# A change to a kernel

A Trainium2 kernel in Tile for eight cores. Each change is traced through the code before it is run; then its result is given, and at the end why.

## The inputs

From the reference program:

~~~python
kernel_name = 'mk_flamingo_gated_d1_seqx_r8_52c833'
~~~

The reference program's inputs, by name, type and shape, before any split over the cores:

~~~text
x: bfloat16 [64, 64, 256]
ctx_512: bfloat16 [64, 64, 64]
g_xattn: bfloat16 [1]
g_ffn: bfloat16 [1]
L0_xattn_Wq: bfloat16 [256, 256]
L0_xattn_Wkv_expand: bfloat16 [512, 64]
L0_xattn_Wout: bfloat16 [256, 256]
L0_ffn_W_up: bfloat16 [1024, 256]
L0_ffn_b_up: bfloat16 [1024]
L0_ffn_W_down: bfloat16 [128, 1024]
L0_ffn_b_down: bfloat16 [128]
L0_ffn_W_q: bfloat16 [1024, 128]
L0_ffn_keys: bfloat16 [8, 45, 2, 64]
L0_ffn_down_embed: bfloat16 [2048, 128]
L0_ffn_up_embed: bfloat16 [2048, 256]
~~~

## The kernel

This version passes the check below.

~~~python
import concourse.bass as bass
import concourse.tile as tile
from concourse import mybir
BF = mybir.dt.bfloat16
F16 = mybir.dt.float16
F32 = mybir.dt.float32
I32 = mybir.dt.int32
U16 = mybir.dt.uint16
A = mybir.AluOpType
AF = mybir.ActivationFunctionType
X = mybir.AxisListType.X
NT = 4
NK = 45
WIDE = (0,1,2,3)
NWARM = 22
def input_shard_spec():
    ax = ("core_a", "core_b", "hbm")
    return {"x": (ax, None, None), "ctx_512": (ax, None, None)}
def kernel(tc, ins, outs):
    nc = tc.nc
    V, S, P, T = nc.vector, nc.scalar, nc.gpsimd, nc.tensor
    x = ins["x"][:].rearrange("b s d -> (b s) d")
    ctx = ins["ctx_512"][:].rearrange("b s d -> (b s) d")
    of = outs[0][:].rearrange("b s d -> (b s) d").rearrange("(r t p) d -> p r t d", r=8, t=NT)
    PS = bass.MemoryType.PSUM
    with tc.tile_pool(name="w", bufs=1) as w, \
         tc.tile_pool(name="act", bufs=2) as act, \
         tc.tile_pool(name="psS", bufs=1, space=PS) as pS, \
         tc.tile_pool(name="psA", bufs=1, space=PS) as pA, \
         tc.tile_pool(name="psB", bufs=2, space=PS) as pB, \
         tc.tile_pool(name="psR", bufs=2, space=PS) as pR:
        x_sb = w.tile([128, NT, 256], BF, name="x_sb")
        ctx_sb = w.tile([128, NT, 64], BF, name="ctx_sb")
        wq = w.tile([128, 2, 256], BF, name="wq")
        wkv = w.tile([128, 4, 64], BF, name="wkv")
        wo = w.tile([128, 2, 256], BF, name="wo")
        wup = w.tile([128, 8, 256], BF, name="wup")
        wdn = w.tile([128, 1024], BF, name="wdn")
        wrq = w.tile([128, 8, 128], BF, name="wrq")
        keys = w.tile([120, 3, 128], BF, name="keys")
        de = w.tile([128, 16, 128], BF, name="de")
        ue = w.tile([128, 16, 256], BF, name="ue")
        bb = w.tile([128, 9 * 128], BF, name="bb")
        gg = w.tile([128, 2], BF, name="gg")
        xr = x.rearrange("(t p) d -> p t d", p=128)
        nc.sync.dma_start(out=x_sb[:, 0:2], in_=xr[:, 0:2])
        nc.sync.dma_start(out=x_sb[:, 2:4], in_=xr[:, 2:4])
        nc.scalar.dma_start(out=ctx_sb[:], in_=ctx.rearrange("(t p) d -> p t d", p=128))
        nc.sync.dma_start(out=wq[:], in_=ins["L0_xattn_Wq"][:].rearrange("(c p) i -> p c i", p=128))
        nc.scalar.dma_start(out=wkv[:], in_=ins["L0_xattn_Wkv_expand"][:].rearrange("(c p) i -> p c i", p=128))
        nc.sync.dma_start(out=wo[:], in_=ins["L0_xattn_Wout"][:].rearrange("(c p) i -> p c i", p=128))
        nc.sync.dma_start(out=gg[:, 0:1], in_=ins["g_xattn"][:].unsqueeze(0).to_broadcast([128, 1]))
        nc.sync.dma_start(out=gg[:, 1:2], in_=ins["g_ffn"][:].unsqueeze(0).to_broadcast([128, 1]))
        V.memset(bb[:], 0.0)
        nc.sync.dma_start(out=wup[:], in_=ins["L0_ffn_W_up"][:].rearrange("(c p) i -> p c i", p=128))
        nc.sync.dma_start(out=bb[0:1, 0:1024], in_=ins["L0_ffn_b_up"][:].unsqueeze(0))
        nc.sync.dma_start(out=bb[0:1, 1024:1152], in_=ins["L0_ffn_b_down"][:].unsqueeze(0))
        nc.sync.dma_start(out=wdn[:], in_=ins["L0_ffn_W_down"][:])
        nc.sync.dma_start(out=keys[:], in_=ins["L0_ffn_keys"][:].rearrange("h k p n -> (h k) (p n)").rearrange("(c r) n -> r c n", r=120))
        wqr = ins["L0_ffn_W_q"][:].rearrange("(p2 h n) d -> p2 n h d", p2=2, h=8)
        nc.sync.dma_start(out=wrq[0:64, :, :], in_=wqr[0])
        nc.sync.dma_start(out=wrq[64:128, :, :], in_=wqr[1])
        nc.sync.dma_start(out=de[:], in_=ins["L0_ffn_down_embed"][:].rearrange("(p c) d -> p c d", p=128))
        uer = ins["L0_ffn_up_embed"][:].rearrange("(a h b) d -> h a b d", h=2, b=16)
        for h in range(2):
            nc.sync.dma_start(out=ue[64 * h:64 * h + 64], in_=uer[h])
        zz = w.tile([128, 256], BF, name="zz")
        V.memset(zz[:], 0.0)
        wps = pS.tile([128, 1024], F32, name="wps", tag="s")
        for _ in range(NWARM):
            T.matmul(wps[:, 0:256], lhsT=zz[:, 0:128], rhs=zz[:, 0:256], start=True, stop=True)
        idb = w.tile([128, 128], BF, name="idb")
        idh = w.tile([128, 128], F16, name="idh")
        warm = w.tile([128, 1], F32, name="warm")
        V.memset(warm[:], 0.0)
        S.activation(out=warm[:], in_=warm[:], func=AF.Exp)
        mhalf = w.tile([128, 1], F32, name="mhalf")
        V.memset(mhalf[:], -0.5)
        for d in (idb, idh):
            V.memset(d[:], 0.0)
            P.affine_select(out=d[:], in_=d[:], compare_op=A.not_equal, fill=1.0, base=0, pattern=[[-1, 128]], channel_multiplier=1)
        hm = w.tile([128, 4], F32, name="hm")
        V.memset(hm[:], 0.25)
        for h in range(2):
            s = hm[64 * h:64 * h + 64]
            P.affine_select(out=s, in_=s, pattern=[[-16, 4]], compare_op=A.is_ge, fill=0.0, base=0, channel_multiplier=1)
            P.affine_select(out=s, in_=s, pattern=[[16, 4]], compare_op=A.is_ge, fill=0.0, base=15, channel_multiplier=-1)
        cb1 = w.tile([128, 64], BF, name="cb1")
        V.memset(cb1[:], 0.0)
        for h in range(2):
            P.affine_select(out=cb1[64 * h:64 * h + 64], in_=cb1[64 * h:64 * h + 64],
                            pattern=[[-1, 64]], compare_op=A.is_ge, fill=-1e30, base=0, channel_multiplier=1)
        cbias = w.tile([128, 8, 64], BF, name="cbias")
        V.tensor_copy(out=cbias[:], in_=cb1[:].unsqueeze(1).to_broadcast([128, 8, 64]))
        ex = w.tile([128, 16, 64], BF, name="ex")
        V.memset(ex[:], 0.0)
        P.affine_select(out=ex[:], in_=ex[:], compare_op=A.not_equal, fill=1.0, base=0, pattern=[[-1, 16], [0, 64]], channel_multiplier=1)
        ones = w.tile([128, 128], BF, name="ones")
        V.memset(ones[:], 1.0)
        vb = w.tile([128, 8, 8, 34], BF, name="vb")
        V.memset(vb[:], 0.0)
        V.memset(vb[0:64, :, :, 16:17], 1.0)
        V.memset(vb[64:128, :, :, 33:34], 1.0)
        kio = w.tile([128, 8, NK], I32, name="kio")
        P.iota(kio[:], pattern=[[0, 8], [1, NK]], base=0, channel_multiplier=0)
        io64i = w.tile([128, 64, 2], I32, name="io64i")
        P.iota(io64i[:], pattern=[[1, 64], [0, 2]], base=0, channel_multiplier=0)
        io64 = w.tile([128, 64, 2], F16, name="io64")
        P.tensor_copy(out=io64[:], in_=io64i[:])
        iowi = w.tile([128, 2, 64, 2], I32, name="iowi")
        P.iota(iowi[:], pattern=[[1, 2], [2, 64], [0, 2]], base=0, channel_multiplier=0)
        iow = w.tile([128, 128, 2], F16, name="iow")
        P.tensor_copy(out=iow[:].rearrange("p (h a) two -> p h a two", h=2), in_=iowi[:])
        flip = [0]
        import itertools
        pools = itertools.cycle([pR])
        def evac(o, i, scale=None):
            flip[0] ^= 1
            if flip[0]:
                S.copy(out=o, in_=i) if scale is None else S.mul(out=o, in_=i, mul=scale)
            else:
                V.tensor_copy(out=o, in_=i) if scale is None else V.tensor_scalar(out=o, in0=i, scalar1=scale, scalar2=None, op0=A.mult)
        def transposes(dst, srcs, kp=128, scale=None, per=8, pool=None):
            m = srcs[0].shape[0]
            for i0 in range(0, len(srcs), per):
                k = min(per, len(srcs) - i0)
                pt = (pool or pR).tile([128, 1024], BF, name="pt", tag="b")
                for i in range(k):
                    T.transpose(pt[0:kp, i * m:(i + 1) * m], srcs[i0 + i], idb[0:m, 0:m])
                evac(dst(i0, k), pt[0:kp, 0:k * m].rearrange("p (k m) -> p k m", k=k), scale)
        flat = lambda t, m=128: (lambda i0, k: t[:, i0 * m:(i0 + k) * m].rearrange("p (k m) -> p k m", k=k))
        def stats(srcs, tag):
            n = len(srcs)
            mv = act.tile([128, n, 2], F32, name="mv" + tag, tag="mv" + tag, bufs=4)
            for i, src in enumerate(srcs):
                st = act.tile([128, V.BN_STATS_DIM], F32, name="st", tag="st", bufs=4)
                V.bn_stats(out=st[:], in_=src)
                V.bn_aggr(out=mv[:, i, :], in_=st[:])
            rs = act.tile([128, 2, n], F32, name="rs" + tag, tag="rs" + tag, bufs=4)
            V.tensor_scalar(out=rs[:, 0, :], in0=mv[:, :, 1], scalar1=1e-5, scalar2=None, op0=A.add)
            P.tensor_tensor(out=rs[:, 1, :], in0=rs[:, 0, :], in1=mhalf[:].to_broadcast([128, n]), op=A.pow)
            return [(mv[:, i, 0:1], rs[:, 1, i:i + 1]) for i in range(n)]
        def normalize(dst, src, mr):
            V.tensor_scalar(out=dst, in0=src, scalar1=mr[0], scalar2=mr[1], op0=A.subtract, op1=A.mult)
        x1 = w.tile([128, NT, 256], F32, name="x1")
        tg = w.tile([128, 2], F32, name="tg")
        S.activation(out=tg[:], in_=gg[:], func=AF.Tanh)
        tgh = w.tile([128, 1], F32, name="tgh")
        S.mul(out=tgh[:], in_=tg[:, 1:2], mul=0.5)
        ctxT = w.tile([64, 512], BF, name="ctxT")
        transposes(flat(ctxT), [ctx_sb[:, t, :] for t in range(NT)], kp=64)
        wkvT = w.tile([64, 512], BF, name="wkvT")
        transposes(flat(wkvT), [wkv[:, c, :] for c in range(4)], kp=64)
        wqT = w.tile([128, 2 * 256], BF, name="wqT")
        transposes(flat(wqT), [wq[:, co, ci * 128:(ci + 1) * 128] for ci in range(2) for co in range(2)])
        mr = stats([x_sb[:, t, :] for t in range(NT)], "a")
        xn_ = w.tile([128, NT, 256], BF, name="xn_")
        xnT = w.tile([128, 2, 512], BF, name="xnT")
        for h in range(2):
            pt = pB.tile([128, 2, 2, 128], BF, name="ptx", tag="b")
            for t in (2 * h, 2 * h + 1):
                normalize(xn_[:, t, :], x_sb[:, t, :], mr[t])
                for c in range(2):
                    T.transpose(pt[:, c, t % 2, :], xn_[:, t, c * 128:(c + 1) * 128], idb[:])
            (S.copy if h == 0 else V.tensor_copy)(out=xnT[:, :, 256 * h:256 * h + 256], in_=pt[:].rearrange("p c t q -> p c (t q)"))
        pk = pS.tile([128, 2, 512], F32, name="pk", tag="s")
        for co in range(2):
            T.matmul(pk[:, co], lhsT=wkvT[:, co * 128:(co + 1) * 128], rhs=ctxT[:], start=True, stop=True)
        kt = w.tile([128, 2, 512], BF, name="kt")
        S.copy(out=kt[:, 0], in_=pk[:, 0])
        V.tensor_copy(out=kt[:, 1], in_=pk[:, 1])
        kp = w.tile([128, 4, 2, 512], BF, name="kp")
        for h, eng in ((0, V), (1, P)):
            for j in range(4):
                eng.tensor_scalar(out=kp[:, j, :, 256 * h:256 * h + 256], in0=kt[:, :, 256 * h:256 * h + 256], scalar1=hm[:, j:j + 1], scalar2=None, op0=A.mult)
        pq = pA.tile([128, 2, 512], F32, name="pq", tag="a")
        qT = w.tile([128, 2, 512], BF, name="qT")
        for h in range(2):
            hs = slice(256 * h, 256 * h + 256)
            for co in range(2):
                for ci in range(2):
                    T.matmul(pq[:, co, hs], lhsT=wqT[:, ci * 256 + co * 128: ci * 256 + co * 128 + 128], rhs=xnT[:, ci, hs], start=ci == 0, stop=ci == 1)
            (S.copy if h == 0 else V.tensor_copy)(out=qT[:, :, hs], in_=pq[:, :, hs])
        nms = [w.tile([128, 128], BF, name=f"nm{i}") for i in range(2)]
        for n in nms:
            V.memset(n[:], 0.0)
        woT = w.tile([128, 2 * 256], BF, name="woT")
        def make_v():
            vw = wkvT[:, 256:512].rearrange("l (j two d) -> l two j d", two=2, d=16)
            for h in range(2):
                pv = pR.tile([128, 4, 8, 16], F32, name="pv", tag="b")
                for b in range(4):
                    t0 = (h * 4 + b) * 64
                    for d in range(2):
                        T.matmul(pv[64 * d:64 * d + 64, b], lhsT=ctxT[:, t0:t0 + 64], rhs=vw[:, d], start=True, stop=True)
                S.copy(out=vb[0:64, 4 * h:4 * h + 4, :, 0:16], in_=pv[0:64])
                V.tensor_copy(out=vb[64:128, 4 * h:4 * h + 4, :, 17:33], in_=pv[64:128])
            transposes(flat(woT), [wo[:, co, ci * 128:(ci + 1) * 128] for ci in range(2) for co in range(2)], scale=tg[:, 0:1])
        mr2, aoTs = {}, {}
        def attention(ts):
            ps, pe, pT, po, ao, aoT, nmT = {}, {}, {}, {}, {}, {}, {}
            for t in ts:
                pool, tag = ((pS, "s"), (pA, "a"))[t % 2]
                ps[t] = pool.tile([128, 2, 2, 4, 64], F32, name="ps", tag=tag)
                for rg in range(2):
                    T.matmul(ps[t][:, rg], lhsT=idb[:], rhs=cbias[:], start=True, stop=False, skip_group_check=True)
                for b in range(2):
                    t0 = t * 128 + 64 * b
                    for co in range(2):
                        for rg in range(2):
                            T.matmul(ps[t][64 * b:64 * b + 64, rg, co], lhsT=qT[64 * rg:64 * rg + 64, co, t0:t0 + 64],
                                     rhs=kp[64 * rg:64 * rg + 64, :, co, t0:t0 + 64], start=False, stop=True, skip_group_check=True)
            if ts[0] == 0:
                make_v()
            for t in ts:
                psf = ps[t][:].rearrange("p r c j k -> p (r c j) k")
                nm = nms[t % 2]
                for rg in range(2):
                    V.tensor_reduce(out=nm[:, 8 * rg:8 * rg + 8], in_=psf[:, 8 * rg:8 * rg + 8], axis=X, op=A.max, negate=True)
                pnm = pB.tile([128, 128], F32, name="pnm", tag="b")
                T.matmul(pnm[:], lhsT=nm[:], rhs=idb[:], start=True, stop=True)
                nmT[t] = act.tile([128, 128], BF, name="nmT", tag="nmT")
                S.copy(out=nmT[t][:], in_=pnm[:])
            for t in ts:
                psf = ps[t][:].rearrange("p r c j k -> p (r c j) k")
                pe[t] = act.tile([128, 16, 64], BF, name="pe", tag="pe")
                for rg in range(2):
                    T.matmul(ps[t][:, rg], lhsT=nmT[t][:], rhs=ex[:, 8 * rg:8 * rg + 8, :], start=False, stop=True, skip_group_check=True)
                    S.activation(out=pe[t][:, 8 * rg:8 * rg + 8], in_=psf[:, 8 * rg:8 * rg + 8], func=AF.Exp)
            for t in ts:
                pt = pB.tile([128, 8, 128], BF, name="pt", tag="b")
                pef = pe[t][:].rearrange("p (i two) k -> p i (two k)", two=2)
                pT[t] = act.tile([128, 8, 128], BF, name="pT", tag="pT")
                for i in range(8):
                    T.transpose(pt[:, i, :], pef[:, i, :], idb[:])
                for h in range(2):
                    (V.tensor_copy if t < 2 and h == 0 else S.copy)(out=pT[t][:, 4 * h:4 * h + 4], in_=pt[:, 4 * h:4 * h + 4])
            for t in ts:
                po[t] = pB.tile([128, 8, 2, 17], F32, name="po", tag="b")
                for i in range(8):
                    rg, co, jj = i // 4, (i // 2) % 2, i % 2
                    hp = co * 4 + rg * 2 + jj
                    for b in range(2):
                        T.matmul(po[t][64 * b:64 * b + 64, hp], lhsT=pT[t][:, i, 64 * b:64 * b + 64], rhs=vb[:, t * 2 + b, hp, :], start=True, stop=True)
                rsum = act.tile([128, 8, 2, 1], F32, name="rsum", tag="rsum")
                V.reciprocal(out=rsum[:], in_=po[t][:, :, :, 16:17])
                ao[t] = act.tile([128, 8, 2, 16], BF, name="ao", tag="ao")
                V.tensor_tensor(out=ao[t][:], in0=po[t][:, :, :, 0:16], in1=rsum[:].to_broadcast([128, 8, 2, 16]), op=A.mult)
            for t in ts:
                aof = ao[t][:].rearrange("p a b c -> p (a b c)")
                pt2 = pB.tile([128, 2, 128], BF, name="pt2", tag="b")
                for c in range(2):
                    T.transpose(pt2[:, c, :], aof[:, c * 128:(c + 1) * 128], idb[:])
                aoT[t] = aoTs[t] = act.tile([128, 2, 128], BF, name="aoT", tag="aoT", bufs=4)
                S.copy(out=aoT[t][:], in_=pt2[:])
            for t in ts:
                pw = pB.tile([128, 256], F32, name="pw", tag="b")
                T.matmul(pw[:], lhsT=idb[:], rhs=x_sb[:, t, :], start=True, stop=False)
                for c in range(2):
                    T.matmul(pw[:], lhsT=aoT[t][:, c, :], rhs=woT[:, c * 256:(c + 1) * 256], start=False, stop=c == 1)
                S.copy(out=x1[:, t, :], in_=pw[:])
                mr2[t] = stats([pw[:]], "b")[0]
        wupT = w.tile([128, 2 * 1024], F16, name="wupT")
        wdnT = w.tile([128, 8 * 128], F16, name="wdnT")
        deT = w.tile([128, 2048], F16, name="deT")
        keysT = w.tile([128, 360], BF, name="keysT")
        mk = w.tile([128, 720], F16, name="mk")
        def weights_a():
            transposes(flat(wupT), [wup[:, c, ci * 128:(ci + 1) * 128] for ci in range(2) for c in range(8)], per=4)
            transposes(flat(wdnT), [wdn[:, c * 128:(c + 1) * 128] for c in range(8)], scale=0.5, per=4)
        def weights_b():
            transposes(flat(keysT, 120), [keys[:, c, :] for c in range(3)])
            for p2 in range(2):
                pm = pR.tile([128, 8, NK], F32, name="pm", tag="b")
                for h in range(8):
                    T.matmul(pm[:, h, :], lhsT=wrq[64 * p2:64 * p2 + 64, h, :], rhs=keysT[64 * p2:64 * p2 + 64, h * NK:(h + 1) * NK], start=True, stop=True)
                evac(mk[:, p2 * 360:(p2 + 1) * 360], pm[:].rearrange("p h k -> p (h k)"))
            dv = deT[:].rearrange("d (p c) -> d c p", c=16)
            transposes(lambda i0, k: dv[:, i0:i0 + k, :], [de[:, c, :] for c in range(16)], per=4)
        xnT2 = w.tile([128, 2, 512], F16, name="xnT2")
        h1 = w.tile([128, 8, 512], F16, name="h1")
        hT = w.tile([128, 512], F16, name="hT")
        send = w.tile([128, NT, 256], BF, name="send")
        every = w.tile([128, NT, 8, 256], BF, name="every")
        def ffn_in(t):
            ts = slice(t * 128, (t + 1) * 128)
            xn = act.tile([128, 256], F16, name="xn", tag="xnh")
            normalize(xn[:], x1[:, t, :], mr2[t])
            pl = pR if t < 2 else pB
            pt = pl.tile([128, 2, 128], F16, name="pt", tag="b")
            for c in range(2):
                T.transpose(pt[:, c, :], xn[:, c * 128:(c + 1) * 128], idh[:])
            S.copy(out=xnT2[:, :, ts], in_=pt[:])
            for c4 in range(2):
                pu = pl.tile([128, 4, 128], F32, name="pu", tag="b")
                for k in range(4):
                    c = c4 * 4 + k
                    T.matmul(pu[:, k], lhsT=bb[:, c * 128:(c + 1) * 128], rhs=ones[:], start=True, stop=False)
                    for ci in range(2):
                        T.matmul(pu[:, k], lhsT=wupT[:, ci * 1024 + c * 128: ci * 1024 + c * 128 + 128], rhs=xnT2[:, ci, ts], start=False, stop=ci == 1)
                th = act.tile([128, 4, 128], F32, name="th", tag="th")
                S.activation(out=th[:], in_=pu[:], func=AF.Tanh, scale=0.5)
                V.scalar_tensor_tensor(out=h1[:, c4 * 4:c4 * 4 + 4, ts], in0=th[:], scalar=1.0, in1=pu[:], op0=A.add, op1=A.mult)
            ph = pl.tile([128, 128], F32, name="ph", tag="b")
            T.matmul(ph[:], lhsT=bb[:, 1024:1152], rhs=ones[:], start=True, stop=False)
            for c in range(8):
                T.matmul(ph[:], lhsT=wdnT[:, c * 128:(c + 1) * 128], rhs=h1[:, c, ts], start=False, stop=c == 7)
            S.copy(out=hT[:, ts], in_=ph[:])
        pr = lambda ap: ap.rearrange("p (t two) -> p t two", two=2)
        def ffn_retrieve(t):
            lh = hT[:, t * 128:(t + 1) * 128]
            pk = act.tile([128, 16, NK], I32, name="spk", tag="spk")
            pss = pS.tile([128, 2, 512], F32, name="pss", tag="s")
            for p2 in range(2):
                T.matmul(pss[:, p2, 0:360], lhsT=lh, rhs=mk[:, p2 * 360:(p2 + 1) * 360], start=True, stop=True)
                V.scalar_tensor_tensor(out=pk[:, p2 * 8:p2 * 8 + 8, :].rearrange("p h k -> p (h k)"), in0=pss[:, p2, 0:360].bitcast(I32), scalar=-64, in1=kio[:].rearrange("p h k -> p (h k)"), op0=A.bitwise_and, op1=A.bitwise_or)
            top = act.tile([128, 16, 8], F32, name="top", tag="top")
            for i in range(16):
                V.max(out=top[:, i, :], in_=pk[:, i, :].bitcast(F32))
            zs = act.tile([128, 2048], F16, name="zs", tag="zs", bufs=2)
            for c2 in range(2):
                pzz = pS.tile([128, 2, 512], F32, name="pzz", tag="s")
                for c in range(2):
                    T.matmul(pzz[:, c], lhsT=lh, rhs=deT[:, (c2 * 2 + c) * 512:(c2 * 2 + c + 1) * 512], start=True, stop=True)
                S.copy(out=zs[:, c2 * 1024:(c2 + 1) * 1024], in_=pzz[:].rearrange("p a b -> p (a b)"))
            ki = act.tile([128, 16, 8], I32, name="ki", tag="ki")
            V.tensor_scalar(out=ki[:], in0=top[:].bitcast(I32), scalar1=63, scalar2=None, op0=A.bitwise_and)
            dd = act.tile([128, 16, 8], F32, name="dd", tag="dd")
            V.tensor_tensor(out=dd[:], in0=top[:], in1=top[:, :, 0:1].to_broadcast([128, 16, 8]), op=A.subtract)
            kx = ki[:, 0:8, :]
            ky = ki[:, 8:16, :]
            dx, dy = dd[:, 0:8, :], dd[:, 8:16, :]
            cs = act.tile([128, 8, 20], F32, name="cs", tag="cs")
            ci_ = act.tile([128, 8, 20], I32, name="ci_", tag="ci_")
            V.tensor_scalar(out=cs[:, :, 0:8], in0=dy, scalar1=-1.0, scalar2=None, op0=A.add)
            V.tensor_scalar(out=cs[:, :, 8:15], in0=dx[:, :, 1:8], scalar1=-1.0, scalar2=None, op0=A.add)
            V.scalar_tensor_tensor(out=cs[:, :, 15:18], in0=dy[:, :, 1:4], scalar=-1.0, in1=dx[:, :, 1:2].to_broadcast([128, 8, 3]), op0=A.add, op1=A.add)
            V.scalar_tensor_tensor(out=cs[:, :, 18:20], in0=dx[:, :, 2:4], scalar=-1.0, in1=dy[:, :, 1:2].to_broadcast([128, 8, 2]), op0=A.add, op1=A.add)
            for o, i, n in (((0, 8), (0, 1), (0, 8)), ((8, 15), (1, 8), (0, 1)), ((15, 18), (1, 2), (1, 4)), ((18, 20), (2, 4), (1, 2))):
                sz = [128, 8, o[1] - o[0]]
                V.scalar_tensor_tensor(out=ci_[:, :, o[0]:o[1]], in0=kx[:, :, i[0]:i[1]].to_broadcast(sz), scalar=float(NK), in1=ky[:, :, n[0]:n[1]].to_broadcast(sz), op0=A.mult, op1=A.add)
            V.scalar_tensor_tensor(out=ci_[:], in0=cs[:].bitcast(I32), scalar=-2048, in1=ci_[:], op0=A.bitwise_and, op1=A.bitwise_or)
            top2 = act.tile([128, 8, 8], F32, name="top2", tag="top2", bufs=4)
            for h in range(8):
                V.max(out=top2[:, h, :], in_=ci_[:, h, :].bitcast(F32))
            lo = top2[:].bitcast(U16).rearrange("p h (k two) -> p (h k) two", two=2)[:, :, 0]
            idx = act.tile([128, 65], U16, name="idx", tag="idx", bufs=4)
            V.memset(idx[:, 64:65], 0)
            V.tensor_scalar(out=idx[:, 0:64], in0=lo, scalar1=2047, scalar2=None, op0=A.bitwise_and)
            z16 = act.tile([128, 65 * 16], F16, name="z16", tag="z16", bufs=4)
            for k in range(2):
                P.indirect_copy(out=z16[:, k * 512:k * 512 + 528], data=zs[:], idxs=idx[:, k * 32:k * 32 + 33], i_know_this_is_slow=True)
            return z16, idx, top2
        def ffn_onehot(t, z16, idx, top2):
            ab = act.tile([128, 2, 64], U16, name="ab", tag="ab")
            V.tensor_scalar(out=ab[:, 0], in0=idx[:, 0:64], scalar1=4 if t in WIDE else 5, scalar2=None, op0=A.logical_shift_right)
            V.tensor_scalar(out=ab[:, 1], in0=idx[:, 0:64], scalar1=15 if t in WIDE else 31, scalar2=None, op0=A.bitwise_and)
            wab = act.tile([128, 3, 64], F16, name="wab", tag="wab", bufs=3)
            S.copy(out=wab[:, 1:3, :], in_=ab[:])
            ew = act.tile([128, 8, 8], F32, name="ew", tag="ew")
            S.activation(out=ew[:], in_=top2[:], func=AF.Exp)
            sm = act.tile([128, 8], F32, name="sm", tag="sm")
            V.tensor_reduce(out=sm[:], in_=ew[:], axis=X, op=A.add)
            V.reciprocal(out=sm[:], in_=sm[:])
            V.tensor_tensor(out=wab[:, 0, :].rearrange("p (h k) -> p h k", h=8), in0=ew[:], in1=sm[:].unsqueeze(2).to_broadcast([128, 8, 8]), op=A.mult)
            ptw = pR.tile([128, 3, 64], F32, name="ptw", tag="b")
            for s in (1, 2, 0):
                for b in range(2):
                    T.matmul(ptw[64 * b:64 * b + 64, s, :], lhsT=wab[:, s, :], rhs=idh[:, 64 * b:64 * b + 64], start=True, stop=True)
            trs = act.tile([128, 3, 64], F16, name="trs", tag="trs", bufs=3)
            S.copy(out=trs[:], in_=ptw[:])
            na, nb, tg_, io = (128, 16, "w", iow) if t in WIDE else (64, 32, "", io64)
            ox = act.tile([128, 32, na, 2], BF, name="ox", tag="ox" + tg_, bufs=2)
            V.tensor_tensor(out=ox[:], in0=pr(trs[:, 1, :]).unsqueeze(2).to_broadcast([128, 32, na, 2]), in1=io[:].unsqueeze(1).to_broadcast([128, 32, na, 2]), op=A.is_equal)
            oe = act.tile([128, 32, nb, 2], BF, name="oe", tag="oe" + tg_, bufs=2)
            V.tensor_tensor(out=oe[:], in0=pr(trs[:, 2, :]).unsqueeze(2).to_broadcast([128, 32, nb, 2]), in1=io64[:, 0:nb].unsqueeze(1).to_broadcast([128, 32, nb, 2]), op=A.is_equal)
            return z16, trs, ox, oe
        def ffn_weigh(t, z16, trs, ox, oe):
            ptz = pR.tile([128, 64], F32, name="ptz", tag="b")
            for q in range(16):
                for k in range(2):
                    for b in range(2):
                        r0 = 64 * b + 32 * k
                        T.matmul(ptz[r0:r0 + 32, q::16], lhsT=z16[:, k * 512 + q:k * 512 + 512:16], rhs=idh[:, 64 * b + q:64 * b + 64:16], start=True, stop=True, tile_position=(0, r0))
            zw = act.tile([128, 64], F32, name="zw", tag="zw")
            V.tensor_tensor(out=zw[:], in0=ptz[:], in1=trs[:, 0, :], op=A.mult)
            en = act.tile([128, 64], F32, name="en", tag="en")
            S.activation(out=en[:], in_=zw[:], func=AF.Tanh, scale=0.5)
            cT = act.tile([128, 64], BF, name="cT", tag="cT", bufs=3)
            V.scalar_tensor_tensor(out=cT[:], in0=en[:], scalar=1.0, in1=zw[:], op0=A.add, op1=A.mult)
            nb = 16 if t in WIDE else 32
            oy = act.tile([128, 32, nb, 2], BF, name="oy", tag="oyw" if t in WIDE else "oy")
            for eng, c in ((V, 0), (V if t in WIDE else P, 1)):
                eng.tensor_tensor(out=oy[:, c * 16:c * 16 + 16], in0=oe[:, c * 16:c * 16 + 16], in1=pr(cT[:])[:, c * 16:c * 16 + 16].unsqueeze(2).to_broadcast([128, 16, nb, 2]), op=A.mult)
            return ox, oy
        def ffn_out(t, ox, oy):
            asb = act.tile([128, 16, 128], BF, name="asb", tag="asb")
            for c in range(2):
                if c == 0:
                    pa = pA.tile([128, 2, 32, 16], F32, name="pa", tag="a")
                    pas = [pa[:, 0], pa[:, 1]]
                else:
                    pas = [pB.tile([128, 32, 16], F32, name="pa1", tag="b")[:] for _ in range(2)]
                for s in range(32):
                    q = c * 32 + s
                    if t in WIDE:
                        for b in range(2):
                            T.matmul(pas[b][:, s, :], lhsT=ox[64 * b:64 * b + 64, q // 2, :, q % 2],
                                     rhs=oy[64 * b:64 * b + 64, q // 2, :, q % 2], start=True, stop=True)
                        continue
                    for h in range(2):
                        for b in range(2):
                            T.matmul(pas[b][64 * h:64 * h + 64, s, :], lhsT=ox[64 * b:64 * b + 64, q // 2, :, q % 2],
                                     rhs=oy[64 * b:64 * b + 64, q // 2, 16 * h:16 * h + 16, q % 2], start=True, stop=True)
                for b in range(2):
                    S.activation(out=asb[:, :, 64 * b + c * 32:64 * b + c * 32 + 32].rearrange("p b s -> p s b"), in_=pas[b], func=AF.Copy, scale=tgh[:])
            pf = pB.tile([128, 256], F32, name="pf", tag="b")
            T.matmul(pf[:], lhsT=idb[:], rhs=x_sb[:, t, :], start=True, stop=False)
            for c in range(2):
                T.matmul(pf[:], lhsT=aoTs[t][:, c, :], rhs=woT[:, c * 256:(c + 1) * 256], start=False, stop=False)
            for b in range(16):
                T.matmul(pf[:], lhsT=asb[:, b, :], rhs=ue[:, b, :], start=False, stop=b == 15)
            S.copy(out=send[:, t, :], in_=pf[:])
            with tc.collective(replica_groups=[list(range(8))], shared_outs=[every[:, t]], sems=1) as cc:
                (recv,) = cc.sems
                inc = cc.remote_dma_broadcast_einops(every[:, t], send[:, t, :], remote_sem=recv, repeat="R p f -> S p R f")
                cc.wait_inc(recv, inc, acquire=[every[:, t]])
            nc.sync.dma_start(out=of[:, :, t, :], in_=every[:, t])
        r, o = {}, {}
        attention((0, 1))
        weights_a()
        weights_b()
        ffn_in(0)
        ffn_in(1)
        attention((2, 3))
        r[0] = ffn_retrieve(0)
        ffn_in(2)
        ffn_in(3)
        r[1] = ffn_retrieve(1)
        r[0] = ffn_onehot(0, *r[0])
        o[0] = ffn_weigh(0, *r[0])
        r[2] = ffn_retrieve(2)
        r[1] = ffn_onehot(1, *r[1])
        r[3] = ffn_retrieve(3)
        o[1] = ffn_weigh(1, *r[1])
        ffn_out(0, *o[0])
        r[2] = ffn_onehot(2, *r[2])
        o[2] = ffn_weigh(2, *r[2])
        ffn_out(1, *o[1])
        r[3] = ffn_onehot(3, *r[3])
        o[3] = ffn_weigh(3, *r[3])
        ffn_out(2, *o[2])
        ffn_out(3, *o[3])
~~~

## The check

Each version is built for the chip and then run in the instruction-level simulator with its race detector on. The run must end, and the outputs must be finite and agree with the reference within bounds. A version can fail by a data race, a semaphore race, a deadlock, NaN or inf, wrong values, a read of memory that it has not written, or a refusal by the build. The simulator fills memory that was never written with NaN and refuses most reads of bytes that still belong to an earlier tile. Tile gives a tile its slot at its first write; tiles of one tag take their slots in the order in which the code first writes them, while other ready work may be reordered; a deadlock over slots is found when the kernel is built.

## Change 1, to the kernel above

~~~diff
--- before.py
+++ after.py
@@ -11,7 +11,7 @@
 X = mybir.AxisListType.X
 NT = 4
 NK = 45
-WIDE = (0,1,2,3)
+WIDE = (2, 3)
 NWARM = 22
 def input_shard_spec():
     ax = ("core_a", "core_b", "hbm")
@@ -278,7 +278,6 @@
             dv = deT[:].rearrange("d (p c) -> d c p", c=16)
             transposes(lambda i0, k: dv[:, i0:i0 + k, :], [de[:, c, :] for c in range(16)], per=4)
         xnT2 = w.tile([128, 2, 512], F16, name="xnT2")
-        h1 = w.tile([128, 8, 512], F16, name="h1")
         hT = w.tile([128, 512], F16, name="hT")
         send = w.tile([128, NT, 256], BF, name="send")
         every = w.tile([128, NT, 8, 256], BF, name="every")
@@ -291,6 +290,7 @@
             for c in range(2):
                 T.transpose(pt[:, c, :], xn[:, c * 128:(c + 1) * 128], idh[:])
             S.copy(out=xnT2[:, :, ts], in_=pt[:])
+            h1 = act.tile([128, 8, 128], F16, name="h1", tag="h1")
             for c4 in range(2):
                 pu = pl.tile([128, 4, 128], F32, name="pu", tag="b")
                 for k in range(4):
@@ -300,11 +300,11 @@
                         T.matmul(pu[:, k], lhsT=wupT[:, ci * 1024 + c * 128: ci * 1024 + c * 128 + 128], rhs=xnT2[:, ci, ts], start=False, stop=ci == 1)
                 th = act.tile([128, 4, 128], F32, name="th", tag="th")
                 S.activation(out=th[:], in_=pu[:], func=AF.Tanh, scale=0.5)
-                V.scalar_tensor_tensor(out=h1[:, c4 * 4:c4 * 4 + 4, ts], in0=th[:], scalar=1.0, in1=pu[:], op0=A.add, op1=A.mult)
+                V.scalar_tensor_tensor(out=h1[:, c4 * 4:c4 * 4 + 4], in0=th[:], scalar=1.0, in1=pu[:], op0=A.add, op1=A.mult)
             ph = pl.tile([128, 128], F32, name="ph", tag="b")
             T.matmul(ph[:], lhsT=bb[:, 1024:1152], rhs=ones[:], start=True, stop=False)
             for c in range(8):
-                T.matmul(ph[:], lhsT=wdnT[:, c * 128:(c + 1) * 128], rhs=h1[:, c, ts], start=False, stop=c == 7)
+                T.matmul(ph[:], lhsT=wdnT[:, c * 128:(c + 1) * 128], rhs=h1[:, c], start=False, stop=c == 7)
             S.copy(out=hT[:, ts], in_=ph[:])
         pr = lambda ap: ap.rearrange("p (t two) -> p t two", two=2)
         def ffn_retrieve(t):
@@ -347,7 +347,7 @@
             idx = act.tile([128, 65], U16, name="idx", tag="idx", bufs=4)
             V.memset(idx[:, 64:65], 0)
             V.tensor_scalar(out=idx[:, 0:64], in0=lo, scalar1=2047, scalar2=None, op0=A.bitwise_and)
-            z16 = act.tile([128, 65 * 16], F16, name="z16", tag="z16", bufs=4)
+            z16 = act.tile([128, 65 * 16], F16, name="z16", tag="z16", bufs=3)
             for k in range(2):
                 P.indirect_copy(out=z16[:, k * 512:k * 512 + 528], data=zs[:], idxs=idx[:, k * 32:k * 32 + 33], i_know_this_is_slow=True)
             return z16, idx, top2
@@ -369,11 +369,15 @@
                     T.matmul(ptw[64 * b:64 * b + 64, s, :], lhsT=wab[:, s, :], rhs=idh[:, 64 * b:64 * b + 64], start=True, stop=True)
             trs = act.tile([128, 3, 64], F16, name="trs", tag="trs", bufs=3)
             S.copy(out=trs[:], in_=ptw[:])
-            na, nb, tg_, io = (128, 16, "w", iow) if t in WIDE else (64, 32, "", io64)
-            ox = act.tile([128, 32, na, 2], BF, name="ox", tag="ox" + tg_, bufs=2)
-            V.tensor_tensor(out=ox[:], in0=pr(trs[:, 1, :]).unsqueeze(2).to_broadcast([128, 32, na, 2]), in1=io[:].unsqueeze(1).to_broadcast([128, 32, na, 2]), op=A.is_equal)
-            oe = act.tile([128, 32, nb, 2], BF, name="oe", tag="oe" + tg_, bufs=2)
-            V.tensor_tensor(out=oe[:], in0=pr(trs[:, 2, :]).unsqueeze(2).to_broadcast([128, 32, nb, 2]), in1=io64[:, 0:nb].unsqueeze(1).to_broadcast([128, 32, nb, 2]), op=A.is_equal)
+            na, nb, io = (128, 16, iow) if t in WIDE else (64, 32, io64)
+            ox = act.tile([128, 8192], BF, name="ox", tag="ox")
+            ox = ox[:, 0:64 * na].rearrange("p (q a two) -> p q a two", a=na, two=2)
+            n = 32 * 64 // na // 2
+            for c in range(0, 32, n):
+                V.tensor_tensor(out=ox[:, c:c + n], in0=pr(trs[:, 1, :])[:, c:c + n].unsqueeze(2).to_broadcast([128, n, na, 2]), in1=io[:].unsqueeze(1).to_broadcast([128, n, na, 2]), op=A.is_equal)
+            oe = act.tile([128, 2048], BF, name="oe", tag="oe")
+            oe = oe[:, 0:64 * nb].rearrange("p (q a two) -> p q a two", a=nb, two=2)
+            V.tensor_tensor(out=oe, in0=pr(trs[:, 2, :]).unsqueeze(2).to_broadcast([128, 32, nb, 2]), in1=io64[:, 0:nb].unsqueeze(1).to_broadcast([128, 32, nb, 2]), op=A.is_equal)
             return z16, trs, ox, oe
         def ffn_weigh(t, z16, trs, ox, oe):
             ptz = pR.tile([128, 64], F32, name="ptz", tag="b")
@@ -389,15 +393,23 @@
             cT = act.tile([128, 64], BF, name="cT", tag="cT", bufs=3)
             V.scalar_tensor_tensor(out=cT[:], in0=en[:], scalar=1.0, in1=zw[:], op0=A.add, op1=A.mult)
             nb = 16 if t in WIDE else 32
-            oy = act.tile([128, 32, nb, 2], BF, name="oy", tag="oyw" if t in WIDE else "oy")
-            for eng, c in ((V, 0), (V if t in WIDE else P, 1)):
+            oy = act.tile([128, 2048], BF, name="oy", tag="oy")
+            oy = oy[:, 0:64 * nb].rearrange("p (q a two) -> p q a two", a=nb, two=2)
+            for eng, c in ((V, 0), (P if t < NT - 1 else V, 1)):
                 eng.tensor_tensor(out=oy[:, c * 16:c * 16 + 16], in0=oe[:, c * 16:c * 16 + 16], in1=pr(cT[:])[:, c * 16:c * 16 + 16].unsqueeze(2).to_broadcast([128, 16, nb, 2]), op=A.mult)
             return ox, oy
-        def ffn_out(t, ox, oy):
+        def keep_warm(ox, n):
+            wps = pA.tile([128, 2, 512], F32, name="wps", tag="a")
+            for i in range(4 * n):
+                T.matmul(wps[:, i % 2], lhsT=idb[:], rhs=ox[:, 8 * (i // n) + 2 * (i % n):8 * (i // n) + 2 * (i % n) + 2].rearrange("p a b c -> p (a b c)"), start=True, stop=True)
+        def ffn_select(t, ox, oy):
             asb = act.tile([128, 16, 128], BF, name="asb", tag="asb")
             for c in range(2):
                 if c == 0:
                     pa = pA.tile([128, 2, 32, 16], F32, name="pa", tag="a")
+                    pas = [pa[:, 0], pa[:, 1]]
+                elif t % 2:
+                    pa = pS.tile([128, 2, 32, 16], F32, name="pa", tag="s")
                     pas = [pa[:, 0], pa[:, 1]]
                 else:
                     pas = [pB.tile([128, 32, 16], F32, name="pa1", tag="b")[:] for _ in range(2)]
@@ -414,6 +426,8 @@
                                      rhs=oy[64 * b:64 * b + 64, q // 2, 16 * h:16 * h + 16, q % 2], start=True, stop=True)
                 for b in range(2):
                     S.activation(out=asb[:, :, 64 * b + c * 32:64 * b + c * 32 + 32].rearrange("p b s -> p s b"), in_=pas[b], func=AF.Copy, scale=tgh[:])
+            return asb
+        def ffn_out(t, asb):
             pf = pB.tile([128, 256], F32, name="pf", tag="b")
             T.matmul(pf[:], lhsT=idb[:], rhs=x_sb[:, t, :], start=True, stop=False)
             for c in range(2):
@@ -443,11 +457,15 @@
         r[1] = ffn_onehot(1, *r[1])
         r[3] = ffn_retrieve(3)
         o[1] = ffn_weigh(1, *r[1])
-        ffn_out(0, *o[0])
+        o[0] = ffn_select(0, *o[0])
+        ffn_out(0, o[0])
         r[2] = ffn_onehot(2, *r[2])
         o[2] = ffn_weigh(2, *r[2])
-        ffn_out(1, *o[1])
+        o[1] = ffn_select(1, *o[1])
+        ffn_out(1, o[1])
         r[3] = ffn_onehot(3, *r[3])
         o[3] = ffn_weigh(3, *r[3])
-        ffn_out(2, *o[2])
-        ffn_out(3, *o[3])
+        o[2] = ffn_select(2, *o[2])
+        o[3] = ffn_select(3, *o[3])
+        ffn_out(2, o[2])
+        ffn_out(3, o[3])
~~~

### Trace

1. The diff, in its order.
   - `WIDE = (2, 3)`: tiles t = 0, 1 now take the 64×32 split, t = 2, 3 keep 128×16.
   - `h1` moves from a `w` tile `[128, 8, 512]` to an `act` tile `[128, 8, 128]`, tag `h1`, two slots. Its write and its read drop `ts`.
   - `z16` goes from 4 slots to 3.
   - `ox`, `oe`, `oy` become flat tiles of 8192, 2048 and 2048 BF elements, one tag each, two slots, viewed through `rearrange`. The `ox` compare is split into chunks of `n`.
   - The second half of `oy` goes to `P` for t < 3.
   - `keep_warm` is defined.
   - `ffn_out` is split into `ffn_select` and `ffn_out`. Odd t takes its second `pa` from `pS` tag `s`.
   - At the end, select 3 now precedes out 2.

2. Index split. For narrow t, `ab[:,0]` is idx >> 5 and `ab[:,1]` is idx & 31. idx is at most 44·45+44 = 2024, so the quotient is at most 63 and fits `na = 64`; the remainder fits `nb = 32`. Do both forms give the same row order for `ue`? Narrow writes `pas[b][64 * h:64 * h + 64, s, :]` from `oy[..., 16 * h:16 * h + 16, ...]`, so partition 64h+a, column j holds idx = 32a+16h+j. Wide compares idx >> 4 with `iow`, whose iota `[[1, 2], [2, 64], [0, 2]]` gives h+2a at partition 64h+a, so idx = 16(2a+h)+j. The two are equal, and `ue` is loaded as `(a h b) d -> h a b d`, which matches.

3. `h1`. In `ffn_in(t)` the c4 = 0 trip writes chunks 0..3, c4 = 1 writes 4..7, each 128 columns, matching `th` `[128, 4, 128]`. The eight `ph` matmuls then read `h1[:, c]` for c = 0..7, all written. For slots: `ffn_in(2)` needs the slot of `ffn_in(0)`, whose last reader is the c = 7 matmul of that earlier call. Nothing else reads `h1`; closed.

4. `z16` with 3 slots. The first writes come in the order retrieve 0, 1, 2, 3. The fourth needs z16 of t = 0 freed, whose only readers are the `ptz` matmuls in `ffn_weigh(0)`. The code runs `o[0] = ffn_weigh(0, *r[0])` before `ffn_retrieve(2)`, hence before retrieve 3. Does weigh 0 wait on anything in retrieve 3? It uses `trs`, `oe`, `ptz`, all from t = 0. No cycle.

5. Views and chunks. Narrow: 64·64 = 4096 elements of `ox`, q = 4096/(64·2) = 32; n = 2048//64//2 = 16, so c = 0, 16. Wide: 64·128 = 8192, q = 32; n = 2048//128//2 = 8, so c = 0, 8, 16, 24. Both cover q 0..31. `oe` uses 64·32 = 2048 or 64·16 = 1024 elements, again q = 32, written by one instruction. Narrow leaves 4096 elements of `ox` unwritten; does anything read them? `ffn_select` indexes the view, `ox[64 * b:64 * b + 64, q // 2, :, q % 2]`, with q//2 from 0 to 31 and 64 entries, so only written elements are read. The operands have three free dims, the pair dim having unit step; in1 is `io64` or `iow`, both F16 with `na` entries. Keeping only the access pattern instead of the tile object hides no accessor: each later use is still an instruction on that tile.

6. Slots for `ox`, `oe`, `oy`. `ox`: onehot 0, onehot 1, then onehot 2 needs t = 0 freed by `ffn_select(0)`, which precedes it; onehot 3 needs `ffn_select(1)`, which precedes it. `oe`: onehot 2 needs `ffn_weigh(0)`, earlier. `oy`: weigh 2 needs select 0, weigh 3 needs select 1, both earlier. `trs`, three slots: onehot 3 needs weigh 0, earlier. A single tag shared by narrow and wide tiles is sized for the larger, and both have the same declared size. No first write comes before its releaser.

7. `oy` halves. For t = 0, 1, 2 the vector engine writes q 0..15 and `P` writes q 16..31: disjoint bytes. Is `P` allowed? `oe`, `cT` and `oy` are all SBUF; the Trainium skill's PSUM page bars GpSimd from PSUM only. `oe` and `cT` are vector-engine results, so the reads cross engines and Tile places the waits. The GPSIMD page warns that consecutive Pool instructions do not order different cores; here every partition reads and writes only itself, and neither input comes from a preceding Pool instruction. The earlier `indirect_copy` on Pool writes `z16`, a different tile. The products are 0 or the weight, so the engine choice does not move values materially.

8. Matmul placement, narrow path. lhsT and rhs start at partition 64b and the output at 64h, so row tile 64b, column tile 64h. The PSUM page warns that two row tiles must not write one bank together. `pas[0]` and `pas[1]` are 32·16·4 = 2048 bytes each, one bank each, so row tile b always stays in bank b. Column tiles h = 0, 1 share a bank but use other quadrants. Each matmul is start and stop at once, so cleared written-bits harm no sum. For s = 0, s = 16 and s = 31 the columns are 0, 256 and 496 onward, 16 each: the whole bank is filled before the activation reads it.

9. PSUM slots. `pS` 2 banks, `pA` 2, `pB` 2, `pR` 2: 8 in all, unchanged, since the new `pa` in `pS` is `[128, 2, 32, 16]` F32 = 4096 bytes. Tag `s`: last earlier users are `pss` and `pzz` of retrieve 3, evacuated in that call before select 1. Select 3's tile follows select 1's, freed by its two activations. For even t, two `pa1` tiles take both `pB` slots; their predecessors are read by earlier calls. Select 2 then select 3 then out 2: `pf` follows `pa1`, already evacuated. `asb` has two slots: asb 2 needs out 0, asb 3 needs out 1, both earlier, and 2 and 3 are live together in exactly two slots. `keep_warm` has no caller, so it takes nothing.

10. SBUF bytes, since growth is 8192 − 4096 − 2080 = 2016. In `w`: loads through `gg` 28704; `zz` through `iow` 12672 (41376); `x1` through `woT` 25152 (66528); `wupT` through `mk` 12416 (78944); `xnT2`, `hT`, `send`, `every` 21504 (100448). In `act`: statistics 640; attention tags 11904; `xnh`, `th`, `h1` 9216; retrieve tags 27488, with `z16` 3·2080 = 6240; the onehot, weigh and select tags 62144, with `ox` 32768, `oe` 8192, `oy` 8192, `asb` 8192. That is 111392. Total 211840 against 208·1024 = 212992. It fits by 1152 bytes, small, and the skill's SBUF page gives 208 KiB as approximate.

11. Collectives. `send`, `every[:, t]` and the `recv` semaphore per t are untouched, still in the order 0, 1, 2, 3, same on all cores. `aoTs[t]` has four slots, so out 2 after select 3 still finds its tile.

12. Weighing. No fault was found. The riskiest new access is the narrow matmul into shared banks, closed by `pas[b][64 * h:64 * h + 64, s, :]` with one row tile per bank; after it comes the SBUF total, 1152 bytes under the limit. The forecast is that the version builds, ends and agrees with the reference.

Verdict before the run: it passes the check (chance of passing: 88 in 100).

### Result

The version passed the check.

## Why change 1 passed

A near version was refused by the build:

~~~text
ValueError: Not enough space for pool "act" with 110.8125 kb per partition, max_allocated=0 in MemoryType.SB. There was 101.75 kb per partition left
Pool allocated at kernel.py:34
~~~

From that version to this one:

~~~diff
--- before.py
+++ after.py
@@ -279,5 +279,4 @@
             transposes(lambda i0, k: dv[:, i0:i0 + k, :], [de[:, c, :] for c in range(16)], per=4)
         xnT2 = w.tile([128, 2, 512], F16, name="xnT2")
-        h1 = w.tile([128, 8, 512], F16, name="h1")
         hT = w.tile([128, 512], F16, name="hT")
         send = w.tile([128, NT, 256], BF, name="send")
@@ -292,4 +291,5 @@
                 T.transpose(pt[:, c, :], xn[:, c * 128:(c + 1) * 128], idh[:])
             S.copy(out=xnT2[:, :, ts], in_=pt[:])
+            h1 = act.tile([128, 8, 128], F16, name="h1", tag="h1")
             for c4 in range(2):
                 pu = pl.tile([128, 4, 128], F32, name="pu", tag="b")
@@ -301,9 +301,9 @@
                 th = act.tile([128, 4, 128], F32, name="th", tag="th")
                 S.activation(out=th[:], in_=pu[:], func=AF.Tanh, scale=0.5)
-                V.scalar_tensor_tensor(out=h1[:, c4 * 4:c4 * 4 + 4, ts], in0=th[:], scalar=1.0, in1=pu[:], op0=A.add, op1=A.mult)
+                V.scalar_tensor_tensor(out=h1[:, c4 * 4:c4 * 4 + 4], in0=th[:], scalar=1.0, in1=pu[:], op0=A.add, op1=A.mult)
             ph = pl.tile([128, 128], F32, name="ph", tag="b")
             T.matmul(ph[:], lhsT=bb[:, 1024:1152], rhs=ones[:], start=True, stop=False)
             for c in range(8):
-                T.matmul(ph[:], lhsT=wdnT[:, c * 128:(c + 1) * 128], rhs=h1[:, c, ts], start=False, stop=c == 7)
+                T.matmul(ph[:], lhsT=wdnT[:, c * 128:(c + 1) * 128], rhs=h1[:, c], start=False, stop=c == 7)
             S.copy(out=hT[:, ts], in_=ph[:])
         pr = lambda ap: ap.rearrange("p (t two) -> p t two", two=2)
@@ -348,5 +348,5 @@
             V.memset(idx[:, 64:65], 0)
             V.tensor_scalar(out=idx[:, 0:64], in0=lo, scalar1=2047, scalar2=None, op0=A.bitwise_and)
-            z16 = act.tile([128, 65 * 16], F16, name="z16", tag="z16", bufs=4)
+            z16 = act.tile([128, 65 * 16], F16, name="z16", tag="z16", bufs=3)
             for k in range(2):
                 P.indirect_copy(out=z16[:, k * 512:k * 512 + 528], data=zs[:], idxs=idx[:, k * 32:k * 32 + 33], i_know_this_is_slow=True)
@@ -404,5 +404,5 @@
                 T.matmul(wps[:, i % 2], lhsT=idb[:], rhs=ox[:, 8 * (i // n) + 2 * (i % n):8 * (i // n) + 2 * (i % n) + 2].rearrange("p a b c -> p (a b c)"), start=True, stop=True)
         def ffn_select(t, ox, oy):
-            asb = act.tile([128, 16, 128], BF, name="asb", tag="asb", bufs=3)
+            asb = act.tile([128, 16, 128], BF, name="asb", tag="asb")
             for c in range(2):
                 if c == 0:
~~~

It could most easily have broken on SBUF space. The merged tags `oe` and `oy` each hold two 4096-byte slots, 8192 bytes more together than before.

Three lines keep it within the space, though the total still grows by 2016 bytes over the version before change 1. `h1 = act.tile([128, 8, 128], F16, name="h1", tag="h1")` replaces the 8192-byte tile in pool `w` with two 2048-byte slots. `z16` has `bufs=3`, saving 2080. `asb` stays at the pool's two slots of 4096.

The near version had the full `h1` in `w`, `z16` with four slots and `asb` with three. The message says `act` needed 110.8125 kb (113472 bytes) with 101.75 kb (104192) left. From there to this version `act` changes by +4096 − 2080 − 4096 = −2080, giving 111392. The space left grows by 8192, to 112384. So `act` fits with 992 bytes to spare.

The deciding rule comes from the message: a pool's slots must fit what earlier pools leave per partition.

Fewer slots stay safe by order. `ffn_weigh(0, *r[0])` stands before `ffn_retrieve(3)`, and `ffn_out(1, o[1])` before `ffn_select(3, *o[3])`, so each reused slot has its last reader earlier in the code.

On a chip. No chip run of this version is shown, and a pass in the simulator leaves that open.

The trace in hindsight. The forecast was right. Step 10 decided it: its 111392 for `act` equals the message's 113472 less 2080. Its total of 211840 recounts from the code, but the limit of 212992 and "fits by 1152 bytes" are false for this build: its 100448 in `w` plus the 112384 left gives 212832, so the margin is 992. Step 12 repeats the false value, "1152 bytes under the limit". Steps 4, 6 and 9 close the slot orders correctly. The result settles the space doubt and the builder's acceptance of the flat views, which step 5 closed by reasoning about access patterns rather than from a printed rule. Where the 160 bytes below 208 KiB go is not printed.

To carry over. When a change merges tags into larger flat tiles, add every pool in padded bytes times slots, and treat the Trainium skill's approximate 208 KiB as uncertain by at least the 160 bytes seen here. For each slot count cut to make room, check that the reused slot's last reader comes earlier in the code.
